# A change to a kernel

A Trainium2 kernel in raw Bass. Each change is traced through the code before it is run; then its result is given, and at the end why.

## The inputs

The reference program's inputs, by name, type and shape:

~~~text
L0_attn_u: float32 [4, 1024, 256]
L0_attn_in_w: float32 [256, 768]
L0_attn_in_b: float32 [768]
L0_attn_short_w: float32 [768, 3]
L0_attn_short_b: float32 [768]
L0_attn_mlp_w1: float32 [3, 64]
L0_attn_mlp_b1: float32 [64]
L0_attn_mlp_w2: float32 [64, 64]
L0_attn_mlp_b2: float32 [64]
L0_attn_mlp_w3: float32 [64, 64]
L0_attn_mlp_b3: float32 [64]
L0_attn_mlp_wo: float32 [64, 256]
L0_attn_freq: float32 [1, 64]
L0_attn_filt_bias: float32 [256]
L0_attn_out_w: float32 [256, 256]
L0_attn_out_b: float32 [256]
L0_ffn_w1: float32 [1024, 256]
L0_ffn_b1: float32 [1024]
L0_ffn_w2: float32 [256, 1024]
L0_ffn_b2: float32 [256]
L0_c: float32 [4, 256]
L0_wmod: float32 [256, 1536]
L1_attn_Wq: float32 [256, 1024]
L1_attn_Wk: float32 [256, 256]
L1_attn_Wv: float32 [256, 256]
L1_attn_Wo: float32 [1024, 256]
L1_ffn_Wr: float32 [256, 8]
L1_ffn_br: float32 [8]
L1_ffn_W1: float32 [8, 256, 256]
L1_ffn_b1: float32 [8, 256]
L1_ffn_W2: float32 [8, 256, 256]
L1_ffn_b2: float32 [8, 256]
L1_c: float32 [4, 256]
L1_wmod: float32 [256, 1536]
~~~

## The kernel

This version passes the check below. Parts that the changes do not touch are left out, as marked.

~~~python
from contextlib import ExitStack
import numpy as np
import concourse.bass as bass
from concourse import mybir
F32 = mybir.dt.float32
F32R = mybir.dt.float32r
U32 = mybir.dt.uint32
ALU = mybir.AluOpType
ACT = mybir.ActivationFunctionType
AX = mybir.AxisListType.X
P = 128
B, L, D = 4, 1024, 256
NT = L // P
ND = D // P
HALF = 512
NHALF = L // HALF
EPS = 1e-5
S = 256
NB = L // S
ST = S // P
# ... lines 21 to 38 left out
BLOCKS = tuple((0, j) for j in range(4)) + tuple((1, j) for j in range(8))
# ... lines 40 to 56 left out
        rows = [(u + 2, n - 8)] if n >= 8 else []
    return [(w, i) for w, i in rows if w < HEADS]
EXPERTS, TOPK = 8, 2
# ... lines 60 to 73 stand in the diff
        "q_loaded0": 160, "sum_loaded": 256, "inverse_stored": 256, "inverse_loaded": 256, "rope_stored1": 48,
        "k_loaded0": 48, "w1_loaded0": 16, "w1_loaded1": 16, "expert_loaded0": 48, "expert_loaded1": 48,
        "x_next_loaded": 16, "l0_loaded": 112}
SETUP = -1
MADE = {"mod_picked": 1, "var_done": 2, "rstd_done": 2, "hrow_done": 8, "hT_done": 4, "h_lo_done": 4}
# ... lines 79 to 82 left out
def shape_constants():
# ... lines 84 to 86 left out
    fwd = np.concatenate([np.cos(ang), np.sin(ang)], axis=1)
    fwd = fwd.reshape(2, ST, P, 2 * S).transpose(2, 0, 1, 3)
    inv = np.concatenate([np.sin(ang[S:]), -np.cos(ang[S:]), np.cos(ang[S:]) + np.sin(ang[S:])], axis=1).T / S
    inv = inv.reshape(3 * ST, P, S).transpose(1, 0, 2)
# ... lines 91 to 96 left out
    decay = np.exp(-t * np.abs(deltas)).reshape(NT, P, D).transpose(1, 0, 2)
# ... lines 98 to 103 left out
    return {"fwd": c(fwd), "inv": c(inv), "zT": c(z.T), "decay": c(decay), "rope": c(rope)}
def adaln_hyena_binffn_gqa_moe(nc, d, out, gate_scratch, kf_scratch, q_scratch, k_scratch, inverse_scratch, scratch):
    es = ExitStack()
    with es:
        def sb(name, shape, dt=F32, stack=es):
            return stack.enter_context(nc.sbuf_tensor(name, shape, dt))
# ... lines 110 to 117 left out
        mrow = sb("mrow", [P, L])
        wr = sb("wr", [P, 2, ND, EXPERTS], F32R)
        br = sb("br", [1, EXPERTS])
# ... lines 121 to 127 stand in the diff
        alpha1 = sb("alpha1", [P, NH1])
        rows = sb("rows", [P, 2, D])
        alpha2 = sb("alpha2", [P, D])
# ... lines 131 to 134 left out
        terms, gates, escale = mix[:, 0:3, :], mix[:, 4:8, :], mix[:, 3:9:5, :]
# ... lines 136 to 147 left out
        work = sb("work", [P, 4, HALF])
# ... lines 149 to 152 left out
        with ExitStack() as a:
# ... lines 154 to 156 left out
            out_w = sb("out_w", [P, ND, D], F32, a)
            fwd = sb("fwd", [P, ST, 2 * S], F32, a)
            with ExitStack() as ak:
                inv = sb("inv", [P, 3 * ST, S], F32, ak)
                Kf = sb("Kf", [P, NB, 3, ST * D], F32, ak)
                with ExitStack() as a0:
                    fwd_old = sb("fwd_old", [P, ST, 2 * S], F32, a0)
                    kern = sb("kern", [P, NT, D], F32, a0)
                    decay = sb("decay", [P, NT, D], F32, a0)
                    w2T = sb("w2T", [P, NH1, D], F32, a0)
# ... lines 167 to 172 stand in the diff
                    wr_raw = sb("wr_raw", [P, ND, EXPERTS], F32, a0)
                    cT = sb("cT", [P, 2, ND, B], F32, a0)
                    grow = sb("grow", [B, 2, 2 * D], F32, a0)
                    ones = sb("ones", [P, P], F32, a0)
                with ExitStack() as a1:
                    x1 = sb("x1", [P, L], F32, a1)
                    x0 = sb("x0", [P, ND, L], F32, a1)
                    vx = sb("vx", [P, ND, L], F32, a1)
                    vrow = sb("vrow", [P, NT, D], F32, a1)
                    Ya = sb("Ya", [P, NB - 1, 3, ST * D], F32, a1)
# ... lines 183 to 187 left out
                       rope[:, :, :].rearrange("p c n -> p (c n)")[:, 0:QKV]]
            three = lambda flat: flat[:, 0:3 * ST * D].rearrange("p (k n) -> p k n", k=3)
# ... lines 190 to 195 stand in the diff
        with ExitStack() as a:
            with ExitStack() as a3:
# ... lines 198 to 254 left out
        def load_next(dma, h):
            cols = slice(h * HALF, (h + 1) * HALF)
            one = flat_split(2 * h + 1)[32:HD]
            for half in (0, HD):
                dma(qhh[half:half + HD, 1, cols].bitcast(F32), one[:, 0:2])\
                    .then_inc(q_loaded(1)[0] if h else s["next_loaded"], 16)
            dma(q2[0:HD, 1, cols].bitcast(F32), one[:, 2:4])\
                .then_inc(q2_loaded(1)[0] if h else s["next_loaded"], 16)
        ps = es.enter_context(nc.psum_tensor("ps", [P, 8, HALF], F32))
        weights_stored = sem("weights_stored")
        stored = sem("stored")
# ... lines 266 to 272 stand in the diff
                 "q_loaded0",
                 "q_loaded1", "q_loaded2", "q2_loaded0", "q2_loaded1", "k_loaded0", "k_loaded1", "v_done", "nm_done", "nmr_done", "m_loaded0",
# ... lines 275 to 277 left out
                 "expert_loaded0", "expert_loaded1", "egelu_done", "x_done"]
# ... lines 279 to 282 left out
        freed = [sem(f"freed{i}") for i in range(8)]
        now = {"batch": SETUP}
        def at(name, n):
            if now["batch"] == SETUP:
                return s[name], n
            return s[name], n + MADE.get(name, 0) + now["batch"] * EACH.get(name, 0)
# ... lines 289 to 299 left out
                return at("low_pool", len(POOL_LOW) * u + POOL_LOW.index((c, j)) + 1)
            return at("low_dve", len(DVE_LOW) * u + DVE_LOW.index((c, j)) + 1)
# ... lines 302 to 308 stand in the diff
            if j == 1:
                return at("prod_done", 1)
            return at("re_read", 1)
# ... lines 312 to 315 left out
        class Banks:
# ... lines 317 to 321 left out
            def take(self, pe, key, n=1, until=None, at=None, counted=True):
                if at is None:
                    while self.at % n:
                        self.at += 1
                    b = self.low + self.at % (8 - self.low)
                    self.at += n
                else:
                    b = at
                for q in range(b, b + n):
                    if self.owner[q] is not None:
                        pe.wait_ge(*self.owner[q])
                self.uses[b] += counted
                if until is None:
                    self.frees[b] += 1
                    until = (freed[b], self.frees[b])
                for q in range(b, b + n):
                    self.owner[q] = until
                self.chunk[self.batch, key] = (b, self.uses[b])
                return b
# ... lines 341 to 346 left out
        bk = Banks()
# ... lines 348 to 356 left out
        def _(pe):
# ... lines 358 to 384 left out
            def gate(layer):
# ... lines 386 to 391 left out
            def filtered(layer):
# ... lines 393 to 397 left out
                for h in range(NHALF):
                    b = bk.take(pe, ("filter", layer, h), at=h)
                    w = fw1[:, :] if layer == 0 else fw23[:, layer - 1, :]
                    src = zT if layer == 0 else sine
# ... lines 402 to 420 left out
            gate(0)
# ... lines 422 to 424 left out
            b = bk.take(pe, ("alpha2",), at=GATE_BANK[1])
# ... lines 426 to 430 left out
            for t in range(0, NT, 2):
                b = bk.take(pe, ("kern", t), until=at("kern_done", t // 2 + 1), at=(6, 7, 0, 1)[t // 2])
                for u in range(2):
                    i = mm(ps[:, b, u * D:(u + 1) * D], sine[:, (t + u) * P:(t + u + 1) * P], fwo[:, :],
# ... lines 435 to 441 stand in the diff
                for dt in range(ND):
                    b = bk.take(pe, ("ln", k, h, dt), until=at("hT_done", (k * NHALF + h) * ND + dt + 1),
                                at=(2, 3, 5, 4)[2 * h + dt] if now["batch"] == SETUP else None)
                    for u in range(4):
                        t = 4 * h + u
                        if dt == 0:
                            pe.wait_ge(*at("hrow_done", k * NT + t + 1))
# ... lines 449 to 452 left out
            for m in range(1, NB):
# ... lines 454 to 535 left out
            def slot(u, n):
                cols = BLOCKS[n] + columns(u, *BLOCKS[n])
# ... lines 538 to 564 left out
            def gated_rows(dt):
                pe.wait_ge(*at("vx_done", dt + 1))
# ... lines 567 to 572 left out
            def up_rows(n, e):
                for h in range(NHALF):
                    b = bk.take(pe, ("up", n, h), until=at("conv_done", n + 1), at=(2 * n + 4 * (n // 4)) % 8 + h)
                    split_mm(ps[:, b, :], lambda a, q: in_w[:, a, q, e * P:(e + 1) * P],
                             lambda a, q: hT[:, a, q, h * HALF:(h + 1) * HALF], ND).then_inc(ready[b], 1)
            def spectra(j):
                pe.wait_ge(*at("vrow_done", NHALF * (ND - 1) + j // 2 + 1))
                b = bk.take(pe, ("vf", j), 3, at=VBANK[j],
                            until=spectrum_read(j))
                for c in range(2):
                    for f in range(ST):
                        for q in range(ST):
                            i = mm(ps[:, b + c, f * D:(f + 1) * D], fwd[:, q, (ST * c + f) * P:(ST * c + f + 1) * P],
                                   vrow[:, ST * j + q, :], start=q == 0, stop=q == ST - 1)
                    if c == 0:
                        i.then_inc(s["re_done"], 1)
# ... lines 589 to 601 stand in the diff
                        i = mm(ps[:, b, u * S:(u + 1) * S], Yf[blk][:, q // ST, cols], inv[:, q, :],
                               start=q == 0, stop=q == 3 * ST - 1)
                    if u:
# ... lines 605 to 610 stand in the diff
                        for q in range(ND):
                            i = mm(ps[:, b, u * D:(u + 1) * D], x0[:, q, (t + u) * P:(t + u + 1) * P], out_w[:, q, :],
                                   start=q == 0, stop=q == ND - 1)
                    i.then_inc(ready[b], 1)
            def turn_first():
                b = bk.take(pe, ("first",), until=at("first_hi", 1))
                pe.wait_ge(*at("hrow_done", LN_MOE * NT + 1))
# ... lines 618 to 620 left out
            def route():
                pe.wait_ge(*at("first_lo", 1))
                b = bk.take(pe, ("router",))
                split_mm(ps[0:1, b, 0:EXPERTS], lambda a, q: first[:, a, q:q + 1], lambda a, q: wr[:, a, q, :], ND)\
                    .then_inc(ready[b], 1)
            def first_layer(k, h):
                pe.wait_ge(*at("w1_split", k + 1))
# ... lines 628 to 631 left out
            def second_layer(t):
                b = bk.take(pe, ("moe2", t))
# ... lines 634 to 639 left out
            for bi in range(B):
                begin(bi)
                pe.wait_ge(*at("h_lo_done", 0))
                if bi:
                    pe.wait_ge(*at("l0_loaded", 0))
# ... lines 645 to 647 left out
                    up_rows(n, e)
                gated_rows(1)
# ... lines 650 to 657 stand in the diff
                inverse(3)
                normed(LN_FFN, 0)
                long_out(1)
                for h in range(NHALF):
                    h_ready(LN_FFN, h)
                    for n in range(NH1):
                        if (h, n) == (0, FFN_TURN):
                            normed(LN_FFN, 1)
                        b = bk.take(pe, ("ffn1", h, n), until=at("gelu_done", h * NH1 + n + 1))
# ... lines 667 to 669 left out
                for t in range(0, NT, 2):
                    b = bk.take(pe, ("ffn2", t))
# ... lines 672 to 745 left out
        def _(act):
# ... lines 747 to 749 left out
            for dst, src in ((fw1[:, :], d["L0_attn_mlp_w1"]), (fb[:, 3:4], d["L0_attn_freq"])):
                load(dst, src, allow_slow_non_contiguous=True).then_inc(s["loaded_first"], 16)
# ... lines 752 to 772 left out
            A(alpha2[:, :], ps[:, b, 0:D], ACT.Copy, scale=1.0 / HID).then_inc(freed[b], 1)
# ... lines 774 to 776 left out
            def normed(k, h, mod):
                for dt in range(ND):
# ... lines 779 to 784 left out
                    A(hT[:, 0, dt, h * HALF:(h + 1) * HALF], ps[:, b, :], ACT.Identity, **args)\
                        .then_inc(s["hT_done"], 1)
            copy_spectrum(0)
            act.wait_ge(*at("mod_picked", 1))
# ... lines 789 to 808 left out
            def exps(u, c, j):
                n = NBLK * u + 4 * c + j
                lo, hi = max(c * HALF, j * P), (c + 1) * HALF
                b = bk.wait(act, ("cols", u, c, j))
# ... lines 813 to 840 left out
            for bi in range(B):
                begin(bi)
                act.wait_ge(*at("tap_made", 1))
                for n, e in enumerate(E_ORDER):
                    if n == 5:
                        gated_rows(0)
                    dst = tapped(e)
                    for h in range(NHALF):
                        b = bk.wait(act, ("up", n, h))
                        A(dst[:, h * HALF:(h + 1) * HALF], ps[:, b, :], ACT.Identity, scale=short_w[:, e, 2:3],
                          bias=tap_b[:, e:e + 1]).then_inc(s["tap_done"], 1)
# ... lines 852 to 857 left out
                act.wait_ge(*at("mod_picked", 1))
# ... lines 859 to 904 left out
                for h in range(NHALF):
                    normed(LN_MOE, h, modb[:, 1, 2:4])
                    for k in range(TOPK):
                        if h == 0:
                            act.wait_ge(*at(f"expert_loaded{k}", 16 * 3))
                        for n in range(ND):
                            b = bk.wait(act, ("moe1", k, h, n))
                            A(geT[:, k * ND + n, h * HALF:(h + 1) * HALF], ps[:, b, :], ACT.Gelu,
                              bias=b1e[:, k, n:n + 1]).then_inc(s["egelu_done"], 1)
# ... lines 914 to 917 left out
        def _(dve):
            begin(SETUP)
            V = nc.vector
            def modulation(layer):
                b = bk.wait(dve, ("modT", layer))
                V.tensor_copy(modT[:, layer, :, :, :].rearrange("p k t b -> p (k t b)"), ps[:, b, 0:4 * ND * B])\
                    .then_inc(freed[b], 1)
# ... lines 925 to 927 left out
            def copy_gate(layer):
                b = bk.wait(dve, ("gate", layer))
                V.tensor_copy(grow[:, layer, :], ps[0:B, b, :]).then_inc(freed[b], 1)
            def bound_gate(layer):
# ... lines 932 to 939 left out
                V.tensor_tensor(grow[:, layer, :], gabs, gsgn, ALU.mult).then_inc(s["gate_rows"], 1)
                dve.drain()
            def angles(layer):
# ... lines 943 to 947 left out
                for h in range(NHALF):
                    b = bk.wait(dve, ("filter", layer, h))
                    V.tensor_scalar(ang[:, h * HALF:(h + 1) * HALF], ps[0:FILT, b, :], fb[:, layer:layer + 1],
                                    fb[:, 3:4], ALU.add, ALU.mult).then_inc(freed[b], 1)
# ... lines 952 to 959 left out
                V.scalar_tensor_tensor(out=ang[:, :], in0=turn[:, :], scalar=-TWO_PI_LO, in1=ang[:, :],
                                       op0=ALU.mult, op1=ALU.add)
# ... lines 962 to 964 left out
            def mix_spectrum(m):
# ... lines 966 to 968 left out
                V.tensor_tensor(Kf[:, m, 1, :], ps[:, b, :], Kf[:, m, 2, :], ALU.add).then_inc(s["kf_mixed"], 1)
# ... lines 970 to 973 left out
            copy_gate(0)
            dve.wait_ge(*at("loaded_rows", 16))
# ... lines 976 to 984 stand in the diff
                    dve.wait_ge(*at("x_loaded", 16))
                for q in (t, t + 1):
                    V.bn_stats(stat[:, q, :], x[:, q, :])
            def stats(src, tiles):
                for t in tiles:
                    V.bn_stats(stat[:, t, :], src[:, t, :])
            def normed(k, h, src):
# ... lines 992 to 996 left out
                V.tensor_scalar(var[:, four], mv[:, four, 1], EPS, None, ALU.add).then_inc(s["var_done"], 1)
                dve.wait_ge(*at("rstd_done", k * NHALF + h + 1))
                for t in range(4 * h, 4 * h + 4):
                    V.tensor_scalar(hrow[:, t, :], src[:, t, :], mv[:, t, 0:1], rstd[:, t:t + 1],
                                    ALU.subtract, ALU.mult).then_inc(s["hrow_done"], 1)
            def h_low(k, h):
                for dt in range(ND):
                    n = (k * NHALF + h) * ND + dt
                    cols = slice(h * HALF, (h + 1) * HALF)
                    dve.wait_ge(*at("hT_done", n + 1))
# ... lines 1007 to 1014 left out
            def pick_first(bi):
                V.tensor_copy(modn[:, :, :].rearrange("p k t -> p (k t)"),
                              modT[:, 0, 0:2, :, :].rearrange("p k t b -> p (k t) b")[:, :, bi:bi + 1]
                              .rearrange("p n b -> p (n b)")).then_inc(s["mod_picked"], 1)
# ... lines 1019 to 1022 left out
            for h in range(NHALF):
                four = slice(4 * h, 4 * h + 4)
                V.tensor_scalar(var[:, four], mv[:, four, 1], EPS, None, ALU.add).then_inc(s["var_done"], 1)
            pick_first(0)
            for h in range(NHALF):
                dve.wait_ge(*at("rstd_done", h + 1))
                for t in range(4 * h, 4 * h + 4):
                    V.tensor_scalar(hrow[:, t, :], x[:, t, :], mv[:, t, 0:1], rstd[:, t:t + 1],
                                    ALU.subtract, ALU.mult).then_inc(s["hrow_done"], 1)
# ... lines 1032 to 1044 left out
            dve.wait_ge(*at("loaded", 16 * NLOADED))
            split([wr[:, a, :, :] for a in range(2)], wr_raw[:, :, :])
            mix_spectrum(3)
            def add_to_x(name, h, gate, bias=0, norm_follows=True, tiles=None):
                if bias:
                    dve.wait_ge(*at("bias_added", NHALF * (bias - 1) + h + 1))
# ... lines 1051 to 1056 stand in the diff
                    V.tensor_tensor(x[:, t:t + 2, :], x[:, t:t + 2, :], tmp[:, r, :, :], ALU.add)
                    if norm_follows:
                        dve.drain()
                        stats(x, (t, t + 1))
                dve.drain()
            def rotate(k):
                cols = slice(0, HALF) if (k % 2 if k >= 4 else k // 2) == 0 else slice(HALF, L)
                for e in range(2):
                    b = bk.wait(dve, ("rope", k, e))
                    V.tensor_tensor(turned(k)[:, 2 * e:2 * e + 2, :], ps[:, b, :].unsqueeze(1).broadcast_to([P, 2, HALF]),
                                    rope[:, :, cols], ALU.mult).then_inc(s["rope_a"], 1)
            def turn_and_add(k):
# ... lines 1069 to 1071 left out
                V.tensor_tensor(r[:, 1, :], r[:, 1, :], r[:, 2, :], ALU.add).then_inc(s["rope_done_dve"], 1)
# ... lines 1073 to 1077 left out
            def row_maxima(u, i):
# ... lines 1079 to 1081 left out
                V.tensor_tensor_reduce(out=v, in0=v, in1=mrow[:, L - n:L], scale=1.0, scalar=-3e38, op0=ALU.add,
                                       op1=ALU.max, accum_out=mx[:, u % 2, i:i + 1]).then_inc(freed[b], 1)
            def negate(u):
                dve.drain()
                V.tensor_scalar(nm[:, u % 2, :], mx[:, u % 2, :], -1.0, None, ALU.mult).then_inc(s["nm_done"], 1)
# ... lines 1087 to 1100 left out
            def spectrum(j):
                return ps[:, VBANK[j]:VBANK[j] + 3, :]
            def multiply(j, i, dst):
                if j == i:
                    bk.wait(dve, ("vf", j))
                    v = spectrum(j)
                    dve.wait_ge(*at("re_copied", j + 1))
                    V.tensor_tensor(v[:, 2, :], work[:, 3, :], v[:, 1, :], ALU.add)
                    dve.drain()
                return V.tensor_tensor(dst, spectrum(j), Kf[:, i - j, :, :], ALU.mult)
            def measure(c):
# ... lines 1112 to 1114 left out
                V.tensor_scalar(var[:, 2 * c:2 * c + 2], mv[:, 2 * c:2 * c + 2, 1], EPS, None, ALU.add)\
                    .then_inc(s["var_moe"], 1)
            def normalise(c):
                dve.wait_ge(*at("rstd_moe", c + 1))
                for t in (2 * c, 2 * c + 1):
                    V.tensor_scalar(hrow[:, t, :], x[:, t, :], mv[:, t, 0:1], rstd[:, t:t + 1],
                                    ALU.subtract, ALU.mult).then_inc(s["hrow_done"], 1)
            def split_expert(k):
                dve.wait_ge(*at(f"w1_loaded{k}", 16))
                split([w1s[:, k, a, :, :] for a in range(2)], w1e[:, k, :, :], s["w1_split"])
            def measure_next():
                dve.wait_ge(*at("x_next_loaded", 16))
                stats(xn, range(NT))
                dve.drain()
                for t in range(NT):
# ... lines 1130 to 1143 stand in the diff
                V.tensor_copy(modb[:, :, :, :].rearrange("p l k t -> p (l k t)"),
                              modT[:, :, :, :, :].rearrange("p l k t b -> p (l k t) b")[:, :, bi:bi + 1]
                              .rearrange("p n b -> p (n b)")).then_inc(s["mod_picked"], 1)
                for n, e in enumerate(E_ORDER):
                    dst = tapped(e)
                    b = bk.wait(dve, ("up", n, 1)) - 1
                    u = ps[:, b:b + 2, :].rearrange("p a n -> p (a n)")
                    dve.wait_ge(*at("tap_done", NHALF * (n + 1)))
                    dve.wait_ge(*at("edge_done", n + 1))
                    V.scalar_tensor_tensor(out=dst[:, 1:L], in0=u[:, 0:L - 1], scalar=short_w[:, e, 1:2],
                                           in1=dst[:, 1:L], op0=ALU.mult, op1=ALU.add)
                    dve.drain()
# ... lines 1156 to 1183 stand in the diff
                        if (h, n) == (0, FFN_LOW):
                            h_low(LN_FFN, 1)
                        m = h * NH1 + n
                        cols = slice(h * HALF, (h + 1) * HALF)
                        dve.wait_ge(*at("gelu_done", m + 1))
                        if m >= ACT_HIGH:
                            V.tensor_copy(gT[:, 0, n, cols], gfull[:, m % 4, :])
                            dve.drain()
                        V.tensor_tensor(gT[:, 1, n, cols], gfull[:, m % 4, :], gT[:, 0, n, cols].bitcast(F32),
                                        ALU.subtract).then_inc(s["g_lo_done"], 1)
                add_to_x("ffn2", 0, escale[:, 0, :], bias=2)
                normed(LN_ATT, 0, x)
                add_to_x("ffn2", 1, escale[:, 0, :], bias=2, tiles=(4,))
                h_low(LN_ATT, 0)
                add_to_x("ffn2", 1, escale[:, 0, :], bias=2, tiles=(6,))
# ... lines 1199 to 1243 left out
                V.tensor_tensor(score[:, :], ps[0:1, b, 0:EXPERTS], br[:, :], ALU.add).then_inc(freed[b], 1)
# ... lines 1245 to 1260 left out
                if bi + 1 < B:
                    pick_first(bi + 1)
                    for h in range(NHALF):
                        dve.wait_ge(*at("rstd_next", h + 1))
                        for t in range(4 * h, 4 * h + 4):
                            V.tensor_scalar(hrow[:, t, :], xn[:, t, :], mv[:, t, 0:1], rstd[:, t:t + 1],
                                            ALU.subtract, ALU.mult).then_inc(s["hrow_done"], 1)
# ... lines 1268 to 1274 left out
                dve.drain().then_inc(s["x_done"], 1)
        @block.gpsimd
        def _(pool):
            begin(SETUP)
            G = nc.gpsimd
# ... lines 1280 to 1289 left out
            def normed(k, h):
                four = slice(4 * h, 4 * h + 4)
                pool.wait_ge(*at("var_done", k * NHALF + h + 1))
                G.tensor_tensor(rstd[:, four], var[:, four], neghalf[:, four], ALU.pow).then_inc(s["rstd_done"], 1)
            pool.wait_ge(*at("loaded", 16 * NLOADED))
# ... lines 1295 to 1307 left out
            def add_bias(h, n):
# ... lines 1309 to 1311 left out
                q.then_inc(s["bias_added"], 1)
            def normed_then_bias(k, h, n):
                normed(k, h)
                pool.wait_ge(*at("hrow_done", k * NT + 4 * h + 4))
# ... lines 1316 to 1323 left out
            def rotate(k):
# ... lines 1325 to 1327 left out
                G.tensor_tensor(r[:, 1, :], r[:, 1, :], r[:, 2, :], ALU.add).then_inc(s["rope_done"], 1)
# ... lines 1329 to 1335 left out
            for bi in range(B):
                begin(bi)
                pool.drain().then_inc(s["tap_made"], 1)
                for n, e in enumerate(E_ORDER):
                    pool.wait_ge(*at("tap_done", NHALF * n + 1))
                    v = tapped(e)[:, 0:2]
                    G.tensor_tensor(v, v, edge[:, e, :], ALU.add).then_inc(s["edge_done"], 1)
                    if n in (2, 4):
                        pool.wait_ge(*at("conv_done", n))
                        dt = n // 4
                        G.tensor_tensor(vx[:, dt, :], vx[:, dt, :], tapped(ND + dt), ALU.mult).then_inc(s["vx_done"], 1)
                pool.wait_ge(*at("gates_loaded", 16))
                G.tensor_tensor(terms[:, 0, :], rows[:, 0, :], gates[:, 0, :], ALU.mult)
# ... lines 1349 to 1361 stand in the diff
                for h in range(NHALF):
                    normed(LN_ATT, h)
                G.memset(causal[:, :].bitcast(F32), 0.0)
                pool.drain()
                G.affine_select(out=causal[:, :], in_=causal[:, :].bitcast(F32), compare_op=ALU.is_ge, fill=MASKED, base=0,
                                pattern=[[1, P]], channel_multiplier=-1).then_inc(s["causal_made"], 1)
                G.memset(vhi[:, :, :, HD:HD + 1].bitcast(F32), 1.0)
                G.memset(vlo[:, :, :, HD:HD + 1].bitcast(F32), 0.0)
                pool.drain()
                G.memset(k2[HD:HD + 1, :, :].bitcast(F32), 1.0)
# ... lines 1372 to 1385 left out
                for c in range(NT // 2):
                    two = slice(2 * c, 2 * c + 2)
                    pool.wait_ge(*at("var_moe", c + 1))
                    G.tensor_tensor(rstd[:, two], var[:, two], neghalf[:, two], ALU.pow).then_inc(s["rstd_moe"], 1)
# ... lines 1390 to 1397 left out
                G.tensor_tensor(b2e[:, 0, :], b2e[:, 0, :], b2e[:, 1, :], ALU.add)
                pool.drain()
                G.tensor_tensor(terms[:, 2, :], b2e[:, 0, :], escale[:, 1, :], ALU.mult)
                pool.drain()
                pool.wait_ge(*at("hrow_done", (LN_MOE + 1 + (bi + 1 < B)) * NT))
# ... lines 1403 to 1405 left out
        def _(sp):
            begin(SETUP)
            dma = nc.sync.dma_start
            for dst, src in ((zT, d["zT"]), (fb[:, 0:1], d["L0_attn_mlp_b1"])):
                dma(dst, src, allow_slow_non_contiguous=True).then_inc(s["loaded_filter"], 16)
            for dst, src in ((fw23[:, 0, :], d["L0_attn_mlp_w2"]), (fb[:, 1:2], d["L0_attn_mlp_b2"]),
                             (fw23[:, 1, :], d["L0_attn_mlp_w3"]), (fb[:, 2:3], d["L0_attn_mlp_b3"]),
                             (fwo[:, :], d["L0_attn_mlp_wo"])):
# ... lines 1414 to 1427 stand in the diff
            for q in range(ND):
                dma(qkv_raw[q], d["wqkv"][:, q, :]).then_inc(s["loaded_qkv"], 16)
            sp.wait_ge(*at("sgn_done", 2))
            dma(x[:, :, :], d["x"][0].rearrange("(t p) n -> p t n", p=P)).then_inc(s["x_loaded"], 16)
            for dst, src in loads:
                dma(dst, src, allow_slow_non_contiguous=True).then_inc(s["loaded"], 16)
# ... lines 1434 to 1437 left out
            for dst, src in ((wo[:, :, :], d["wo"]), (rope[:, :, :], d["rope"])):
                dma(dst, src).then_inc(s["loaded_late"], 16)
# ... lines 1440 to 1442 left out
            sp.wait_ge(*at("gate_rows", 2))
            dma(gate_scratch, grow[:, :, :].rearrange("b l n -> b (l n)")).then_inc(s["gate_stored"], 16)
            sp.wait_ge(*at("kf_mixed", NB))
            dma(kf_scratch, Kf[:, :, :, :].rearrange("p m k n -> p (m k n)")).then_inc(weights_stored, 16)
            sp.wait_ge(*at("gate_stored", 16))
            for bi in range(B):
                begin(bi)
                if bi:
                    sp.wait_ge(stored, 16 * bi)
                    dma(x[:, :, :], d["x"][bi:bi + 1, :, :].rearrange("a (t p) n -> p (a t) n", p=P))\
                        .then_inc(s["x_loaded"], 16)
                dma(gates[:, :, :].rearrange("p k n -> p (k n)"),
                    gate_scratch[bi:bi + 1, :].broadcast_to([P, 4 * D])).then_inc(s["gates_loaded"], 16)
# ... lines 1456 to 1458 left out
                def load_key(g, cols, done):
                    one = k_scratch[g * 32:(g + 1) * 32, :, cols]
                    dma(khl[0:HD, g % 2, cols].bitcast(F32), one[:, 0:2]).then_inc(done, 16)
                    dma(khl[HD:P, g % 2, cols].bitcast(F32), one[:, 2:4]).then_inc(done, 16)
                    dma(k2[0:HD, g % 2, cols].bitcast(F32), one[:, 0:2]).then_inc(done, 16)
# ... lines 1464 to 1478 left out
                def spread_inverse(u):
# ... lines 1480 to 1485 left out
                    dma(rb[:, :], inverse_scratch[r:r + 1, :].broadcast_to([HD, L])).then_inc(s["inverse_loaded"], 16)
# ... lines 1487 to 1490 left out
                for h, cols in enumerate(half_of):
                    sp.wait_ge(*at("rope_lo", 2 * h + 1))
                    dma(khl[0:HD, 0, cols].bitcast(F32), key[h][:, 0:2]).then_inc(s[f"first_rows{h}"], 16)
                    dma(khl[HD:P, 0, cols].bitcast(F32), key[h][:, 2:4]).then_inc(s[f"first_rows{h}"], 16)
# ... lines 1495 to 1498 left out
                for h, cols in enumerate(half_of):
                    dma(k2[0:HD, 0, cols].bitcast(F32), key[h][:, 0:2]).then_inc(s["first_cols"], 16)
                    dma(q2[0:HD, 0, cols].bitcast(F32), query[h][:, 2:4]).then_inc(s["first_cols"], 16)
# ... lines 1502 to 1540 left out
                for k, one in enumerate(chosen):
                    for dst, src in ((w2e[:, k, :, :], d["W2"][one].rearrange("e p q n -> p (e q) n")),
                                     (b1e[:, k, :], d["b1"][one].rearrange("e p q -> p (e q)")),
                                     (b2e[:, k, :], d["b2"][one, :].broadcast_to([P, D]))):
                        dma(dst, src, allow_slow_non_contiguous=True).then_inc(s[f"expert_loaded{k}"], 16)
                bk.wait(sp, ("out1", NT - 2))
                sp.wait_ge(weights_stored, 16 * 4)
                if bi + 1 < B:
                    for dst, src in ([(flat[n].bitcast(F32), scratch[n]) for n in flat]
# ... lines 1550 to 1552 left out
                        dma(dst, src).then_inc(s["l0_loaded"], 16)
                    sp.wait_ge(*at("l0_loaded", 16 * 7))
                sp.wait_ge(*at("x_done", 1))
# ... lines 1556 to 1559 left out
def layouts(v):
    g = {n: np.ascontiguousarray(v[n]) for n in v}
    tiles = lambda a, n: np.ascontiguousarray(a.reshape(n, P, -1).transpose(1, 0, 2))
    cols = lambda a: np.ascontiguousarray(a.reshape(-1, P).T)
# ... lines 1564 to 1566 left out
    for n in ("L0_attn_mlp_b1", "L0_attn_mlp_b2", "L0_attn_mlp_b3", "L0_attn_freq"):
        o[n] = g[n].reshape(FILT, 1)
# ... lines 1569 to 1572 left out
    o["out_w"] = tiles(g["L0_attn_out_w"], ND)
    o["wo"] = tiles(g["L1_attn_Wo"], HEADS * HD // P)
    o["wr"] = tiles(g["L1_ffn_Wr"], ND)
    o["L1_ffn_br"] = g["L1_ffn_br"].reshape(1, EXPERTS)
# ... lines 1577 to 1583 stand in the diff
    halves = lambda w, n: w.reshape(D, n, HD // 2, 2).transpose(0, 1, 3, 2).reshape(D, n, HD)
    q = halves(g["L1_attn_Wq"], HEADS).reshape(D, KV, GQ, 2, HD // 2).transpose(0, 1, 3, 2, 4).reshape(D, -1)
    k = halves(g["L1_attn_Wk"], KV).reshape(D, KV, 2, HD // 2).transpose(0, 2, 1, 3).reshape(D, -1)
    o["wqkv"] = tiles(np.concatenate([q, k, g["L1_attn_Wv"]], axis=1), ND)
    o["W1"] = np.ascontiguousarray(g["L1_ffn_W1"].reshape(EXPERTS, ND, P, D).transpose(0, 2, 1, 3))
    o["W2"] = np.ascontiguousarray(g["L1_ffn_W2"].reshape(EXPERTS, ND, P, D).transpose(0, 2, 1, 3))
    o["b1"] = np.ascontiguousarray(g["L1_ffn_b1"].reshape(EXPERTS, ND, P).transpose(0, 2, 1))
    o["b2"] = g["L1_ffn_b2"]
    o["cT"] = np.ascontiguousarray(np.stack([g["L0_c"].T, g["L1_c"].T]).reshape(2, ND, P, B).transpose(2, 0, 1, 3))
# ... lines 1593 to 1614 left out
~~~

## The check

Each version is built for the chip and then run in the instruction-level simulator with its race detector on. The run must end, and the outputs must be finite and agree with the reference within bounds. A version can fail by a data race, a semaphore race, a deadlock, NaN or inf, wrong values, a read of memory that it has not written, or a refusal by the build. The simulator fills memory that was never written with NaN and refuses most reads of bytes that still belong to an earlier tile. The race detector takes semaphore waits and drains, with what follows from them, as order. Queue order serves between TensorE's matmuls and transposes, except in the row-tile case below; on another engine it does not order a compute instruction's write after an earlier compute instruction's read, whatever the distance. It also counts as data races, when nothing orders them, two engines on one PSUM bank and 32-partition quadrant, reads included; two matmuls from different row tiles of one tiling mode into one bank and quadrant; and two Pool instructions in which different Q7 cores both read or both write the same 16 partitions, the cores being counted from each operand's start partition. A wait on an engine's compute instruction covers its earlier compute instructions. Most reads of SBUF or PSUM bytes last written under another tensor's name are refused, padding included.

## Change 1, to the kernel above

~~~diff
--- before.py
+++ after.py
@@ -60,14 +60,14 @@
 E_ORDER = (4, 2, 5, 3, 0, 1)
 VBANK = (0, 3, 0, 3)
 LN_FFN, LN_ATT, LN_MOE, LN_NEXT = range(4)
-NLOADED = 11
+NLOADED = 10
 EACH = {"re_done": 4, "pv_done": 192, "tap_done": 12, "vrow_done": 4, "re_copied": 4, "hT_done": 16,
         "gelu_done": 16, "rope_hi": 10, "v_copied": 4, "rest_stored0": 32, "next_loaded": 48, "rest_stored1": 32,
         "q_loaded1": 160, "q2_loaded1": 128, "nmr_done": 16, "exp_done": 192, "o_done": 32, "egelu_done": 8,
-        "mod_picked": 2, "conv_done": 6, "vx_done": 2, "y_dve": 7, "prod_done": 3, "re_read": 1, "yv_done": 4,
+        "mod_picked": 2, "conv_done": 6, "vx_done": 2, "y_dve": 7, "prod_done": 3, "re_read": 2, "yv_done": 4,
         "var_done": 4, "rstd_done": 4, "var_moe": 4, "rstd_moe": 4, "first_hi": 1, "first_lo": 1, "var_next": 1, "rstd_next": 2, "hrow_done": 32, "h_lo_done": 16, "g_lo_done": 16, "rope_a": 20, "rope_done_dve": 1,
         "rope_lo": 10, "nm_done": 16, "low_dve": 80, "inverse_done": 16, "oT_done": 16, "top_done": 1,
-        "w1_split": 2, "x_done": 1, "tap_made": 1, "edge_done": 6, "gates_mixed": 1, "bias_added": 6, "y_pool": 3,
+        "w1_split": 2, "x_done": 1, "tap_made": 1, "edge_done": 6, "gates_mixed": 1, "out_scaled": 1, "bias_added": 6, "y_pool": 2,
         "causal_made": 1, "rope_done": 9, "v_done": 4, "low_pool": 112, "x_loaded": 16,
         "gates_loaded": 16, "first_rows0": 64, "first_cols": 64, "first_rows1": 64, "m_loaded0": 128,
         "q_loaded2": 160, "k_loaded1": 96, "m_loaded1": 128, "rope_stored0": 48, "q2_loaded0": 112,
@@ -121,7 +121,6 @@
         in_b = sb("in_b", [P, INNER // P])
         short_w = sb("short_w", [P, INNER // P, 3])
         short_b = sb("short_b", [P, INNER // P])
-        filt_b = sb("filt_b", [P, ND])
         tap_b = sb("tap_b", [P, INNER // P])
         edge = sb("edge", [P, INNER // P, 2])
         ffn_b1 = sb("ffn_b1", [P, NH1])
@@ -167,6 +166,7 @@
                     fw1 = sb("fw1", [EMB, FILT], F32, a0)
                     fw23 = sb("fw23", [FILT, 2, FILT], F32, a0)
                     fwo = sb("fwo", [FILT, D], F32, a0)
+                    filt_row = sb("filt_row", [1, D], F32, a0)
                     fb = sb("fb", [FILT, 4], F32, a0)
                     ang = sb("ang", [FILT, L], F32, a0)
                     sine = sb("sine", [FILT, L], F32, a0)
@@ -190,6 +190,7 @@
             Yf = [Ya[:, i, :, :] for i in range(NB - 1)] + [three(spare[:, :])]
             made = {(1, 1): work[:, 0:3, :], (1, 2): three(hrow[:, :, :].rearrange("p t n -> p (t n)")),
                     (1, 3): three(spare[:, 3 * ST * D:]), (2, 2): work[:, 0:3, :]}
+            made[2, 3] = made[1, 2]
             with ExitStack() as a2:
                 gfull = sb("gfull", [P, 4, HALF], F32, a2)
                 gT = sb("gT", [P, 2, NH1, L], F32R, a2)
@@ -266,7 +267,7 @@
         names = ["loaded", "loaded_filter", "loaded_first", "loaded_layers", "loaded_c", "loaded_windows", "loaded_mod0", "loaded_mod1", "loaded_in", "loaded_qkv", "loaded_w1", "loaded_w2", "loaded_rows", "const_made", "filter_angle",
                  "filter_sine", "kern_done", "kf_copied", "kf_mixed", "re_done", "re_copied", "re_read", "abs_done", "silu_done", "gate_rows", "gate_stored",
                  "mod_picked", "x_loaded", "x_next_loaded", "gates_loaded", "gates_mixed", "var_moe", "rstd_moe", "first_hi", "first_lo", "var_next", "rstd_next", "var_done",
-                 "rstd_done", "hrow_done", "hT_done", "bias_added", "tap_made", "tap_done", "edge_done", "conv_done", "vx_done",
+                 "rstd_done", "hrow_done", "hT_done", "bias_added", "out_scaled", "tap_made", "tap_done", "edge_done", "conv_done", "vx_done",
                  "vrow_done", "prod_done", "y_dve", "y_pool", "yv_done", "gelu_done", "g_lo_done", "h_lo_done",
                  "w1_split", "sgn_done", "raw_used", "qkv_split", "loaded_late", "l0_loaded", "rope_a", "rope_done", "rope_done_dve", "rope_hi",
                  "rope_lo", "rest_stored0", "rest_stored1", "rope_stored0", "rope_stored1", "first_rows0", "first_rows1", "first_cols", "next_loaded",
@@ -302,7 +303,9 @@
         def spectrum_read(j):
             if j == 1:
                 return at("prod_done", NB - 1)
-            return at("y_dve", (NB, None, NB + 2, NB + 3)[j])
+            if j == 2:
+                return at("re_read", 2)
+            return at("y_dve", NB + 1 if j == 0 else NB + 3)
         def copy_read(j):
             if j == 0:
                 return at("y_dve", 1)
@@ -435,7 +438,7 @@
                            start=True, stop=True)
                 i.then_inc(ready[b], 1)
             gate(1)
-            pe.wait_ge(*at("loaded_windows", 16 * 3))
+            pe.wait_ge(*at("loaded_windows", 16 * 4))
             pe.wait_ge(*at("kern_done", NT // 2))
             kernel_spectrum(0)
             def normed(k, h):
@@ -589,13 +592,10 @@
                 i.then_inc(ready[b], 1)
             def inverse(blk):
                 ip, u = blk // 2, blk % 2
-                if blk == 1:
-                    pe.wait_ge(*at("y_pool", 1))
-                else:
-                    pe.wait_ge(*at("y_dve", (1, None, NB + 1, NB + 3)[blk]))
+                pe.wait_ge(*at("y_dve", (1, 3, NB + 2, NB + 3)[blk]))
                 for dt in range(ND):
                     if u == 0:
-                        bk.take(pe, ("y", ip, dt), at=(6, 0)[ip] + dt)
+                        bk.take(pe, ("y", ip, dt), at=(6, 0)[ip] + dt, until=at("yv_done", ND * ip + dt + 1))
                     b = bk.held(("y", ip, dt))
                     for q in range(3 * ST):
                         cols = slice(q % ST * D + dt * P, q % ST * D + (dt + 1) * P)
@@ -605,6 +605,7 @@
                         i.then_inc(ready[b], 1)
             def long_out(h):
                 pe.wait_ge(*at("yv_done", ND * (h + 1)))
+                pe.wait_ge(*at("out_scaled", 1))
                 for t in range(4 * h, 4 * h + 4, 2):
                     b = bk.take(pe, ("out0", t), at=6 + t // 2 if h == 0 else None)
                     for u in range(2):
@@ -650,8 +651,8 @@
                 spectra(0)
                 spectra(1)
                 inverse(0)
+                inverse(1)
                 spectra(2)
-                inverse(1)
                 spectra(3)
                 long_out(0)
                 inverse(2)
@@ -976,9 +977,12 @@
             V.reduce_sum(alpha1[:, :], w1rows[:, :, :], AX, apply_absolute_value=True)
             modulation(1)
             V.tensor_scalar(alpha1[:, :], alpha1[:, :], 1.0 / D, None, ALU.mult)
-            dve.wait_ge(*at("loaded_windows", 16 * 3))
+            dve.wait_ge(*at("loaded_windows", 16 * 4))
             for t in range(0, NT, 2):
                 b = bk.wait(dve, ("kern", t))
+                if t == 2:
+                    dve.drain()
+                    V.tensor_tensor(kern[0:1, 0, :], kern[0:1, 0, :], filt_row[:, :], ALU.add)
                 V.tensor_tensor(kern[:, t:t + 2, :], ps[:, b, :].rearrange("p (t n) -> p t n", t=2),
                                 decay[:, t:t + 2, :], ALU.mult).then_inc(s["kern_done"], 1)
                 if t == 0:
@@ -1051,6 +1055,12 @@
                 for t in tiles or range(4 * h, 4 * h + 4, 2):
                     b = bk.wait(dve, (name, t))
                     r = (t // 2) % 2
+                    if gate is None:
+                        V.tensor_tensor(x[:, t:t + 2, :], x[:, t:t + 2, :],
+                                        ps[:, b, :].rearrange("p (t n) -> p t n", t=2), ALU.add).then_inc(freed[b], 1)
+                        dve.drain()
+                        stats(x, (t, t + 1))
+                        continue
                     V.tensor_tensor(tmp[:, r, :, :], ps[:, b, :].rearrange("p (t n) -> p t n", t=2),
                                     gate.unsqueeze(1).broadcast_to([P, 2, D]), ALU.mult).then_inc(freed[b], 1)
                     dve.drain()
@@ -1130,14 +1140,11 @@
                     V.bn_aggr(mv[:, t, :], stat[:, t, :])
                 dve.drain()
                 V.tensor_scalar(var[:, :], mv[:, :, 1], EPS, None, ALU.add).then_inc(s["var_next"], 1)
-            def skip_and_gate(ip):
+            def gate_rows(ip):
                 for dt in range(ND):
                     b = bk.wait(dve, ("y", ip, dt))
                     cols = slice(ip * HALF, (ip + 1) * HALF)
-                    V.scalar_tensor_tensor(out=vx[:, dt, cols], in0=vx[:, dt, cols], scalar=filt_b[:, dt:dt + 1],
-                                           in1=ps[:, b, :], op0=ALU.mult, op1=ALU.add).then_inc(freed[b], 1)
-                    dve.drain()
-                    V.tensor_tensor(x0[:, dt, cols], vx[:, dt, cols], x0[:, dt, cols], ALU.mult)\
+                    V.tensor_tensor(x0[:, dt, cols], ps[:, b, :], x0[:, dt, cols], ALU.mult)\
                         .then_inc(s["yv_done"], 1)
             for bi in range(B):
                 begin(bi)
@@ -1156,28 +1163,31 @@
                     V.scalar_tensor_tensor(out=dst[:, 2:L], in0=u[:, 0:L - 2], scalar=short_w[:, e, 0:1],
                                            in1=dst[:, 2:L], op0=ALU.mult, op1=ALU.add).then_inc(s["conv_done"], 1)
                 dve.wait_ge(*at("gate_stored", 16))
-                for i in range(NB):
+                multiply(0, 0, Yf[0]).then_inc(s["y_dve"], 1)
+                multiply(0, 1, Yf[1]).then_inc(s["y_dve"], 1)
+                multiply(1, 1, made[1, 1]).then_inc(s["prod_done"], 1)
+                dve.drain()
+                V.tensor_tensor(Yf[1], Yf[1], made[1, 1], ALU.add).then_inc(s["y_dve"], 1)
+                for i in (2, 3):
                     multiply(0, i, Yf[i]).then_inc(s["y_dve"], 1)
-                for i in range(1, NB):
+                for i in (2, 3):
                     multiply(1, i, made[1, i]).then_inc(s["prod_done"], 1)
+                gate_rows(0)
+                multiply(2, 2, made[2, 2]).then_inc(s["re_read"], 1)
                 dve.wait_ge(*at("y_pool", 1))
-                multiply(2, 2, made[2, 2]).then_inc(s["re_read"], 1)
-                multiply(2, 3, spectrum(2))
-                skip_and_gate(0)
-                dve.wait_ge(*at("y_pool", 2))
-                dve.drain()
+                multiply(2, 3, made[2, 3]).then_inc(s["re_read"], 1)
                 V.tensor_tensor(Yf[2], Yf[2], made[2, 2], ALU.add).then_inc(s["y_dve"], 1)
                 multiply(3, 3, spectrum(3))
-                dve.wait_ge(*at("y_pool", 3))
-                V.tensor_tensor(Yf[3], Yf[3], spectrum(2), ALU.add).then_inc(s["y_dve"], 1)
+                dve.wait_ge(*at("y_pool", 2))
+                V.tensor_tensor(Yf[3], Yf[3], made[2, 3], ALU.add)
                 dve.drain()
                 V.tensor_tensor(Yf[3], Yf[3], spectrum(3), ALU.add).then_inc(s["y_dve"], 1)
                 dve.wait_ge(*at("gates_mixed", 1))
-                add_to_x("out0", 0, gates[:, 0, :], bias=1)
+                add_to_x("out0", 0, None, bias=1)
                 normed(LN_FFN, 0, x)
-                skip_and_gate(1)
+                gate_rows(1)
                 h_low(LN_FFN, 0)
-                add_to_x("out0", 1, gates[:, 0, :], bias=1)
+                add_to_x("out0", 1, None, bias=1)
                 normed(LN_FFN, 1, x)
                 for h in range(NHALF):
                     for n in range(NH1):
@@ -1349,13 +1359,17 @@
                 G.tensor_tensor(terms[:, 1, :], rows[:, 1, :], gates[:, 1, :], ALU.mult)
                 G.tensor_tensor(escale[:, 0, :], alpha2[:, :], gates[:, 1, :], ALU.mult)
                 G.tensor_scalar(escale[:, 1, :], gates[:, 3, :], 1.0 / TOPK, 0.0, ALU.mult, ALU.add)
+                if bi:
+                    pool.wait_ge(*at("l0_loaded", 0))
+                G.tensor_tensor(out_w[:, :, :], out_w[:, :, :], gates[:, 0, :].unsqueeze(1).broadcast_to([P, ND, D]),
+                                ALU.mult).then_inc(s["out_scaled"], 1)
                 pool.drain().then_inc(s["gates_mixed"], 1)
                 pool.wait_ge(*at("x_loaded", 16))
                 for h in range(NHALF):
                     add_bias(h, 0)
-                for i in range(1, NB):
+                for i in range(2, NB):
                     pool.wait_ge(*at("prod_done", i))
-                    pool.wait_ge(*at("y_dve", i + 1))
+                    pool.wait_ge(*at("y_dve", i + 2))
                     G.tensor_tensor(Yf[i], Yf[i], made[1, i], ALU.add).then_inc(s["y_pool"], 1)
                 for h in range(NHALF):
                     normed_then_bias(LN_FFN, h, 1)
@@ -1414,14 +1428,14 @@
                 dma(dst, src, allow_slow_non_contiguous=True).then_inc(s["loaded_layers"], 16)
             w1T = x[:, :, :].rearrange("p t n -> p (t n)")
             dma(w1T, d["w1T"].rearrange("p q n -> p (q n)")).then_inc(s["loaded_w1"], 16)
-            for dst, src in ((decay[:, :, :], d["decay"]), (fwd[:, :, :], d["fwd"][:, 0]),
+            for dst, src in ((filt_row[:, :], d["filt_b"]), (decay[:, :, :], d["decay"]), (fwd[:, :, :], d["fwd"][:, 0]),
                              (fwd_old[:, :, :], d["fwd"][:, 1])):
                 dma(dst, src).then_inc(s["loaded_windows"], 16)
             dma(w1rows[:, :, :], d["L0_ffn_w1"]).then_inc(s["loaded_rows"], 16)
             loads = [(wr_raw[:, :, :], d["wr"]),
                      (inv[:, :, :], d["inv"]), (out_w[:, :, :], d["out_w"]),
                      (br[:, :], d["L1_ffn_br"]), (in_b[:, :], d["in_b"]),
-                     (short_w[:, :, :], d["short_w"]), (short_b[:, :], d["short_b"]), (filt_b[:, :], d["filt_b"]),
+                     (short_w[:, :, :], d["short_w"]), (short_b[:, :], d["short_b"]),
                      (ffn_b1[:, :], d["ffn_b1"]), (rows[:, 0, :], d["L0_attn_out_b"].partition_broadcast(P)),
                      (rows[:, 1, :], d["L0_ffn_b2"].partition_broadcast(P))]
             assert len(loads) == NLOADED
@@ -1577,7 +1591,7 @@
     o["in_b"] = cols(g["L0_attn_in_b"])
     o["short_w"] = tiles(g["L0_attn_short_w"], INNER // P)
     o["short_b"] = cols(g["L0_attn_short_b"])
-    o["filt_b"] = cols(g["L0_attn_filt_bias"])
+    o["filt_b"] = g["L0_attn_filt_bias"].reshape(1, D)
     o["ffn_b1"] = cols(g["L0_ffn_b1"])
     o["L0_attn_out_b"] = g["L0_attn_out_b"]
     o["L0_ffn_b2"] = g["L0_ffn_b2"]
~~~

### Trace

1. Hunks in order.
- Constants: NLOADED 11→10; `re_read` 2, `out_scaled` 1, `y_pool` 2 per batch.
- SBUF: `filt_b` goes; `filt_row` [1, D] enters stack a0; `made[2, 3]` aliases `made[1, 2]` (hrow).
- `spectrum_read` has new thresholds; `loaded_windows` waits become 16*4.
- PE: `inverse` waits, y banks owned until `yv_done`, `long_out` waits `out_scaled`, and `inverse(1)` moves before `spectra(2)`.
- DVE: the filter bias is added into `kern`; `add_to_x` gains a gate-None arm; `gate_rows` replaces `skip_and_gate`; the product sequence is reordered.
- Pool: scales `out_w` by gate 0; adds only Yf[2] and Yf[3].
- SP: loads `filt_row`; layout `filt_b` becomes (1, D).

2. Load counts. The list now holds wr_raw, inv, out_w, br, in_b, short_w, short_b, ffn_b1, rows0, rows1, which is 10, so the assert holds. `loaded_windows` has four DMAs, 64, and both printed waits ask 64. Any other waiter on it is left out.

3. Is `kern[0:1, 0, :] + filt_row` legal, ordered and right? Both operands are SBUF and start on partition 0. `filt_row` lands before the 64 wait. The t=0 product wrote kern[:, 0:2]; at t=2 `dve.drain()` stands before the add. PE reads kern only after `kern_done` 4, whose last increment follows the add, and a wait covers earlier instructions. Tile 0, partition 0 is lag 0, and filt times v is a lag-0 tap, so the convolution carries the removed skip term. The columns are D in order, as reshape(1, D) gives. `filt_row` costs 1 KiB in a0; the total cannot be formed from the print.

4. DVE counts, one batch. (0,0) gives y_dve 1; (0,1) gives 2; (1,1) gives prod 1; after a drain the Yf[1] add gives y 3; (0,2) and (0,3) give 4 and 5; (1,2) and (1,3) give prod 2 and 3; (2,2) and (2,3) give re_read 1 and 2; Yf[2] gives y 6; the final Yf[3] add gives y 7. EACH says 7, 3 and 2: equal. Pool increments y_pool for i=2,3, which is 2: equal.

5. Do thresholds name the last reader?
- Spectrum 0: `NB + 1` = 5, at (0,3).
- Spectrum 1: prod 3, at (1,3).
- Spectrum 2: re_read 2, at (2,3).
- Spectrum 3: 7.
- `inverse` asks 1, 3, 6, 7, each the completed Yf block.
- Pool i=2 asks prod 2 and y 4; i=3 asks prod 3 and y 5.
- The shown `copy_read` values, y 1, prod 1 and re_read 1, fall after the adds that read `work[:, 3, :]`.

All name the right instruction.

6. Does the new PE order lock? `inverse(0)` and `inverse(1)` need y 1 and 3, which need only spectra 0 and 1. DVE then reaches `gate_rows(0)`, waiting for ("y",0,dt), which PE has issued before `spectra(2)`. `spectra(2)` wants y 5, already passed before `gate_rows(0)`; `spectra(3)` wants prod 3, likewise. DVE's (2,2) then finds vf 2. `inverse(2)` takes banks 0 and 1, owned until re_read 2, and needs y 6; neither waits for `inverse(2)`. `gate_rows(1)` follows `normed(LN_FFN, 0)`, and PE's `long_out(1)` follows both. No cycle shows.

7. Bank release. `gate_rows` no longer increments freed, and `take(..., until=yv_done ND*ip+dt+1)` skips `self.frees`, so the counters stay paired. Values are 1,2 for banks 6,7 and 3,4 for banks 0,1, as DVE increments them. `long_out(0)` retakes 6 and 7 after yv 2. The multiply has one PSUM input, which the Trainium skill's PSUM page allows (at most one tensor input). The x0 written by the taps is separated from the gate by drains inside `multiply`.

8. Scaling `out_w`. Column n of the output is multiplied by gate n, constant over rows, and gates is broadcast over partitions, so scaling the weight's columns is equivalent. `unsqueeze(1).broadcast_to([P, ND, D])` matches [P, ND, D]; Pool touches SBUF only. Batch 0: Pool waited on `loaded` 160. Batch 1: `at("l0_loaded", 0)` is 112, seven DMAs. Does that reload include out_w, or would gates multiply cumulatively? Lines 1550-1552 are left out, so that list is not established. PE reads only after `out_scaled`, and SP reloads after ("out1", NT-2), which follows those reads.

9. `add_to_x` with None: x plus one PSUM bank, written in place, then drain, then stats on the same tiles. `bias_added` is waited above. `gates_mixed` still precedes it.

10. Scratch reuse. made[1,1] and made[2,2] share work[0:3]: the Yf[1] add reads it, and (2,2) writes after the drain inside `multiply(2, 2)`. hrow: Pool reads made[1,2] before y_pool 1; DVE waits y_pool 1 before `multiply(2, 3, made[2, 3])`. Yf[3] += made[2,3] comes after the drain inside `multiply(3, 3)`; another drain precedes the spectrum(3) add.

11. One thin place remains: `multiply(2, 2, made[2, 2])` writes work, then a y_pool wait, then (2,3) without a drain, then `V.tensor_tensor(Yf[2], Yf[2], made[2, 2], ALU.add)` reads work. y_pool 1 depends on prod 2 and y 4, so it does not cover (2,2). The removed code had a drain here. The Trainium skill's VectorE page measures stale reads between consecutive DVE ops, and lists one intervening DVE op among the things that remove them; (2,3) is such an op over the same length. The check denies queue order to a write after an earlier read at any distance; this is a read after a write. The passing code's `reduce_sum(alpha1)`, `modulation(1)`, `tensor_scalar(alpha1)` has the same shape as printed, though lines 925-927 are hidden. This stays the main risk rather than a proven fault.

12. Weighing: counts, banks, algebra and PE order agree. The riskiest access is the made[2,2] read, ordered only by the intervening `multiply(2, 3, made[2, 3])`; if the detector wants a drain there, the failure would be a data race. Second is the unseen reload of out_w. The forecast leans to a pass.

Verdict before the run: it passes the check (chance of passing: 60 in 100).

### Result

The version failed with a data race.

~~~text
RaceCondition: Single-core race (core 0)
READ(work) without proper synchronization with prior op WRITE(work) which is DVE instruction #120, but this READ is only synchronized with DVE instructions through #119.
Prior Instruction I-18213 : DVE TensorTensor out=[dt.float32@work_set:[[2048, 128], [1, 1536]]] in=[dt.float32@ps_set:[[4096, 128], [1, 1536]], dt.float32@Kf_set:[[6144, 128], [1, 1536]]] op=AluOpType.mult  update:S[re_read]++1
Current Instruction I-18216 : DVE TensorTensor out=[dt.float32@Ya_set+3072:[[4608, 128], [1, 1536]]] in=[dt.float32@Ya_set+3072:[[4608, 128], [1, 1536]], dt.float32@work_set:[[2048, 128], [1, 1536]]] op=AluOpType.add  update:S[y_dve]++1
~~~

## Trying a fix

Step 11 named it: I-18213, DVE #120, is `multiply(2, 2, made[2, 2])` writing `work`; I-18216 is the `Yf[2]` add reading it, ordered only through #119. A drain between them is needed. The other printed DVE adds of `made` tiles have theirs.

~~~diff
--- before.py
+++ after.py
@@ -1177,4 +1177,5 @@
                 dve.wait_ge(*at("y_pool", 1))
                 multiply(2, 3, made[2, 3]).then_inc(s["re_read"], 1)
+                dve.drain()
                 V.tensor_tensor(Yf[2], Yf[2], made[2, 2], ALU.add).then_inc(s["y_dve"], 1)
                 multiply(3, 3, spectrum(3))
~~~

The drain completes both (2, 2) and (2, 3) before the add reads `work`, so the reported pair is ordered. It raises no semaphore, takes no memory and waits on no other engine, so every count and threshold stays. The remaining risk is a fault that this race hid: the unseen reload of `out_w` in later batches, or a later reuse of banks or scratch. Both look likely to hold. Chance of passing: 85 in 100.

The patched version passed the check.

The run confirms that the drain orders the `Yf[2]` add after both products and that the check finds no further fault; the patched version was not run on a chip. The patch cures the fault and keeps the change whole. The try calls a drain needed, but a wait on `at("re_read", 2)` before the add, or a drain directly after the (2, 2) product, would have ordered the pair as well.

## Why change 1 failed

The deciding rule is the check's: waits and drains, with what follows from them, order a DVE read after a DVE write; queue order, which serves between TensorE's matmuls and transposes except in the row-tile case, does not. The drain that `multiply` holds for j equal to i stands ahead of the (2, 2) product, and (2, 3) skips it.

Before the change, the drains in `skip_and_gate(0)` and the explicit `dve.drain()` after `y_pool` 2 protected this read.

On a chip, the Trainium skill's VectorE page measured that one intervening DVE op removes such a stale read. Harm there is therefore unlikely, though not run.

The trace in hindsight. Step 11 had the exact pair and saw that `y_pool` 1 does not cover it, then declined to call it a fault. It let a chip measurement, "one intervening DVE op", answer a question about the race detector. The check prints what counts as order; its sentence on a write after an earlier read grants nothing to a read after a write.

The precedent of `reduce_sum(alpha1)`, `modulation(1)` and `tensor_scalar(alpha1)` could not support a pass: lines 925-927 are hidden, as the trace itself says, and a drain may stand there. The removed `dve.drain()` directly before the same add was noted and given too little weight. Step 12 carried the error into the forecast.

The totals in steps 4 and 5 hold. The `out_w` reload doubted in step 8 rests on lines that the patched version leaves alone, and that version passed.

To carry over. When work on an engine other than TensorE is reordered or a drain is removed, check each read of bytes that an earlier instruction of that engine wrote, and each write over bytes that an earlier one used, for a drain between the two or a wait that covers the earlier one. An intervening DVE op, which the VectorE page measured as enough on trn2, is not order to this race detector.
